# Mini-embedding add moved from the Vector engine to GpSimd in slices between sort steps, with a later load into another ring region

A Trainium2 kernel in raw Bass, reviewed for correctness before it was run.

## The reference

~~~python
import numpy as np
import jax
import jax.numpy as jnp
def _softmax(x, axis=-1):
    return jax.nn.softmax(x, axis=axis)
def _gelu(x):
    return jax.nn.gelu(x, approximate=True)
def _silu(x):
    return jax.nn.silu(x)
def _sigmoid(x):
    return jax.nn.sigmoid(x)
def _layernorm(x, axis=-1, eps=1e-05):
    m = jnp.mean(x, axis=axis, keepdims=True)
    v = jnp.var(x, axis=axis, keepdims=True)
    return (x - m) / jnp.sqrt(v + eps)
def _scatter_add(tgt, idx, src, axis=0):
    return tgt.at[idx].add(src)
def _segment_sum(src, seg, n):
    return jax.ops.segment_sum(src, seg, n)
kernel_name = 'mk_rec_standalone_d1_rec_r8_f56a24'
def setup_inputs(seed: int=0):
    np.random.seed(seed)
    _w = jnp.asarray
    def _rec_inputs():
        import jax
        import jax.numpy as jnp
        _rk = jax.random.key(seed)
        r_users = jax.random.randint(jax.random.fold_in(_rk, 1), (1024,), 19, 49991, jnp.int32)
        return r_users
    r_users = _rec_inputs()
    def _L0_rec_setup():
        import jax, jax.numpy as jnp
        import numpy as np
        NUM_USERS = 6250
        NUM_ITEMS = 12500
        N_NODES = NUM_USERS + NUM_ITEMS
        NNZ = 250000
        LATENT = 64
        MINI = 16
        N_LAYERS = 3
        BATCH = 1024
        def _propagate(all_emb, rows, cols, vals):
            acc = all_emb
            x = all_emb
            for _ in range(N_LAYERS):
                x = jax.ops.segment_sum(vals[:, None] * x[cols], rows, num_segments=N_NODES)
                acc = acc + x
            return acc / (N_LAYERS + 1)
        def _upsample_nearest(x):
            idx = jnp.arange(LATENT) * MINI // LATENT
            return x[:, idx]
        key = jax.random.key(seed)
        ks = jax.random.split(key, 10)
        return {'emb_user': 0.1 * jax.random.normal(ks[0], (NUM_USERS, LATENT), jnp.float32), 'emb_item': 0.1 * jax.random.normal(ks[1], (NUM_ITEMS, LATENT), jnp.float32), 'bias_user': jnp.zeros((NUM_USERS, 1), jnp.float32), 'bias_item': jnp.zeros((NUM_ITEMS, 1), jnp.float32), 'mm_emb_user': 0.1 * jax.random.normal(ks[2], (NUM_USERS, MINI), jnp.float32), 'mm_emb_item': 0.1 * jax.random.normal(ks[3], (NUM_ITEMS, MINI), jnp.float32), 'graph_vals': jax.random.uniform(ks[4], (NNZ,), jnp.float32) / 32.0, 'users': jax.random.randint(ks[5], (BATCH,), 0, NUM_USERS, jnp.int32), 'graph_rows': jax.random.randint(ks[6], (NNZ,), 0, N_NODES, jnp.int32), 'graph_cols': jax.random.randint(ks[7], (NNZ,), 0, N_NODES, jnp.int32)}
    _L0_rec_all = _L0_rec_setup()
    _L0_rec_in = {k: v for k, v in _L0_rec_all.items() if k in ('emb_user', 'emb_item', 'bias_user', 'bias_item', 'mm_emb_user', 'mm_emb_item', 'graph_vals', 'graph_rows', 'graph_cols')}
    del _L0_rec_all
    return {'r_users': r_users, 'L0_rec_emb_user': _L0_rec_in['emb_user'], 'L0_rec_emb_item': _L0_rec_in['emb_item'], 'L0_rec_bias_user': _L0_rec_in['bias_user'], 'L0_rec_bias_item': _L0_rec_in['bias_item'], 'L0_rec_mm_emb_user': _L0_rec_in['mm_emb_user'], 'L0_rec_mm_emb_item': _L0_rec_in['mm_emb_item'], 'L0_rec_graph_vals': _L0_rec_in['graph_vals'], 'L0_rec_graph_rows': _L0_rec_in['graph_rows'], 'L0_rec_graph_cols': _L0_rec_in['graph_cols']}
def reference(r_users, L0_rec_emb_user, L0_rec_emb_item, L0_rec_bias_user, L0_rec_bias_item, L0_rec_mm_emb_user, L0_rec_mm_emb_item, L0_rec_graph_vals, L0_rec_graph_rows, L0_rec_graph_cols):
    import jax
    import jax.numpy as jnp
    def _L0_rec_ref(emb_user, emb_item, bias_user, bias_item, mm_emb_user, mm_emb_item, graph_vals, users, graph_rows, graph_cols):
        import jax, jax.numpy as jnp
        import numpy as np
        NUM_USERS = 6250
        NUM_ITEMS = 12500
        N_NODES = NUM_USERS + NUM_ITEMS
        NNZ = 250000
        LATENT = 64
        MINI = 16
        N_LAYERS = 3
        BATCH = 1024
        def _propagate(all_emb, rows, cols, vals):
            acc = all_emb
            x = all_emb
            for _ in range(N_LAYERS):
                x = jax.ops.segment_sum(vals[:, None] * x[cols], rows, num_segments=N_NODES)
                acc = acc + x
            return acc / (N_LAYERS + 1)
        def _upsample_nearest(x):
            idx = jnp.arange(LATENT) * MINI // LATENT
            return x[:, idx]
        all_emb = jnp.concatenate([emb_user, emb_item], axis=0)
        light_out = _propagate(all_emb, graph_rows, graph_cols, graph_vals)
        all_users, all_items = (light_out[:NUM_USERS], light_out[NUM_USERS:])
        mm_all = jnp.concatenate([mm_emb_user, mm_emb_item], axis=0)
        mm_out = _propagate(mm_all, graph_rows, graph_cols, graph_vals)
        mm_users, mm_items = (mm_out[:NUM_USERS], mm_out[NUM_USERS:])
        users_emb = all_users[users] + _upsample_nearest(mm_users[users])
        items_emb = all_items + _upsample_nearest(mm_items)
        rating = users_emb @ items_emb.T
        rating = rating + bias_user[users] + bias_item.T
        return jax.nn.sigmoid(rating)
    y = _L0_rec_ref(L0_rec_emb_user, L0_rec_emb_item, L0_rec_bias_user, L0_rec_bias_item, L0_rec_mm_emb_user, L0_rec_mm_emb_item, L0_rec_graph_vals, r_users, L0_rec_graph_rows, L0_rec_graph_cols)
    return y
_drawn_inputs = setup_inputs
def setup_inputs(seed=0):
    import zlib
    import numpy as np
    out = dict(_drawn_inputs(seed))
    spreads = {'L0_rec_bias_user': (0.0, 0.44), 'L0_rec_bias_item': (0.0, 0.1)}
    factors = {'L0_rec_emb_user': 8.0,
     'L0_rec_emb_item': 8.0,
     'L0_rec_mm_emb_user': 8.0,
     'L0_rec_mm_emb_item': 8.0,
     'L0_rec_graph_vals': 8.0}
    for name, (base, spread) in spreads.items():
        noise = np.random.default_rng([zlib.crc32(name.encode()), seed]).standard_normal(out[name].shape)
        drawn = base * np.exp(spread * noise) if base else spread * noise
        out[name] = jnp.asarray(drawn.astype(out[name].dtype))
    for name, factor in factors.items():
        out[name] = (out[name] * factor).astype(out[name].dtype)
    return out
~~~

## The kernel before

This version passed the check below.

Parts that the change does not touch are left out, as marked.

~~~python
import itertools
from contextlib import ExitStack
import concourse.bass as bass
from concourse import mybir
FP32 = mybir.dt.float32
BF16 = mybir.dt.bfloat16
I32 = mybir.dt.int32
U16 = mybir.dt.uint16
U8 = mybir.dt.uint8
ALU = mybir.AluOpType
ACT = mybir.ActivationFunctionType
AX = mybir.AxisListType
P = 128
USERS, ITEMS, F, MINI = 6250, 12500, 64, 16
NODES = USERS + ITEMS
NNZ = 250000
BATCH = 1024
LAYERS = 3
TILES = -(-NODES // P)
LOG_N = 18
WIDE = (1 << LOG_N) // P
LOG_WIDE = LOG_N - 7
T = 1960
LAST_E = NNZ - (P - 1) * T
EVEN_P = (P - 1) // 16 * 16
FILL_ROW = 255 * P
LIFT = 24
SENTINEL = -float(1 << 100)
SUPERS = -(-TILES // 2)
BLOCK = 4
CHUNK = P * BLOCK
RUNS = TILES + 2
PAD = BLOCK - 1
PER_SUPER = PAD * (RUNS - 1) + CHUNK - 1
REAL = -(-(NNZ + SUPERS * PER_SUPER) // CHUNK)
DUMMIES = REAL * CHUNK - NNZ
EXTRA = DUMMIES - SUPERS * PER_SUPER
NEVER = 1.0e6
HALF = 64
ROWS_M = 3 * HALF
MWIDE = 16 * ROWS_M
CHUNKS_M = 4 * ROWS_M
SKIP = CHUNKS_M - REAL
CH0 = SKIP // 4 * 4
CHUNKS = CHUNKS_M - CH0
BODIES = CHUNKS // 16
REST = CHUNKS - BODIES * 16
HALVES = 2 * BODIES + 1
HALF_LOADS = [HALVES, HALVES - 1]
SENT_ROWS = [16 * (8 * BODIES + REST), 16 * 8 * BODIES]
DUOS = CHUNKS // 2
P0 = CH0 // 4
B_FIRST = (2 * HALF * 1024 - DUMMIES) // WIDE
B_EDGE = 2 * HALF * 1024 - DUMMIES - B_FIRST * WIDE
B_LEN = (HALF - B_FIRST) * WIDE
assert CH0 % 4 == 0 and REST == 4 and 0 < B_EDGE < WIDE
OFFSET = (SKIP - CH0) * P
RAISE = 1 << 17
SPARE = CHUNKS * P + 1
MARKS = SUPERS * (RUNS + 1)
MARK_COLS = -(-MARKS // P)
MARK_FIRST, ROW_FIRST, ROW_NEXT, DEST_AT = 10, 114, 119, 124
PIECE_P = [(P0, HALF, HALF + P0), (HALF, 2 * HALF, 0), (2 * HALF, ROWS_M, 2 * HALF)]
UB = 64
MOST_BLOCKS = (NNZ + SUPERS * (PAD * TILES + PAD)) // BLOCK
UNITS = -(-(MOST_BLOCKS + TILES * UB) // UB)
IU = 8
ITERS = -(-UNITS // IU)
ITERS += ITERS % 2
GOTS = 4
LOADS = [-(-(ITERS - g) // GOTS) for g in range(GOTS)]
UNITS = ITERS * IU
assert (ITERS - 2) % GOTS == 0
UCOLS = -(-UNITS // P)
POSTS = UNITS * UB
PARTS = 3
ROW = PARTS * BLOCK * F // 2 + BLOCK // 2
HROW = ROW // 2
assert POSTS % P == 0 and (POSTS // P) % 4 == 0
HG = 14
PAIRS = HG // 2
HIST = T // HG
assert HIST * HG == T and HIST % 2 == 0
VALUES = TILES + 1
PASSES = [(k, [j for j in range(k - 1, -1, -1) if j >= 7] if k > LOG_WIDE else [],
           [j for j in range(k - 1, -1, -1) if j < 7 or k <= LOG_WIDE]) for k in range(1, LOG_N + 1)]
PLACE_ONE = {9: 0, 10: 1, 0: 2, 1: 3, 2: 4, 3: 5, 4: 6, 5: 7, 6: 8, 7: 9, 8: 10}
PLACE_TWO = {16: 0, 17: 1, 11: 2, 12: 3, 13: 4, 14: 5, 15: 6, 9: 7, 10: 8, 7: 9, 8: 10}
STEPS, TURN = [], {}
# ... lines 90 to 95 left out
SORT_STEPS = len(STEPS)
TURNED = [sum(t <= n for t in TURN) for n in range(SORT_STEPS + 1)]
AT = [(n + TURNED[n]) % 2 for n in range(SORT_STEPS + 1)]
OWN_MASK = [t + 1 for t in TURN]
SUBS = [n - sum(m < n for m in OWN_MASK) for n in range(SORT_STEPS + 1)]
WITHIN = {2: 0, 3: 1, 4: 2, 5: 3, 6: 4, 7: 5, 8: 6, 0: 7, 1: 8}
UTILES = -(-USERS // P)
U_LANES = USERS - (UTILES - 1) * P
I_FIRST = UTILES * P - USERS
I_TILES = (NODES // P) - UTILES
I_LAST = NODES - (NODES // P) * P
SIDE = ITEMS // 2
SIDE_TILES = [(USERS + a * SIDE) // P for a in range(2)]
SIDE_LANES = [USERS + a * SIDE - t * P for a, t in enumerate(SIDE_TILES)]
SIDE_TURNS = SIDE_TILES[1] - SIDE_TILES[0] + 1
GROUPS = [(q, min(q + 4, SIDE_TURNS)) for q in range(0, SIDE_TURNS, 4)]
PIECES = [(0, 24), (24, SIDE_TURNS)]
TOT_DONE = 1 + 2 * len(PIECES)
assert SIDE_TILES[1] + SIDE_TURNS == TILES
SPLIT = 21
SPLITS = TILES // SPLIT
assert SPLITS * SPLIT == TILES
XT = PARTS * F
NB = 500
MT = BATCH // P
RATINGS = [(c, min(NB, SIDE - c)) for c in range(0, SIDE, NB)]
def build(nc, users, emb_u, emb_i, bias_u, bias_i, mm_u, mm_i, vals, rows, cols, out):
    lanes_d = nc.dram_tensor("lanes_d", [1, CHUNKS_M * CHUNK], BF16)
    dummies_d = nc.dram_tensor("dummies_d", [1, B_LEN], I32)
    marks_at = nc.dram_tensor("marks_at", [1, MARK_COLS * P], I32)
    marks_value = nc.dram_tensor("marks_value", [1, MARK_COLS * P], FP32)
    places = nc.dram_tensor("places", [SPARE + MARK_COLS * P, 1], FP32)
    lasts_d = nc.dram_tensor("lasts_d", [1, P], FP32)
    carry_d = nc.dram_tensor("carry_d", [1, P], FP32)
    dest_d = nc.dram_tensor("dest_d", [1, CHUNKS * P], I32)
    posts = nc.dram_tensor("posts", [POSTS + CHUNKS * P, ROW], FP32)
    unit_map = nc.dram_tensor("unit_map", [P, UCOLS], I32)
    user_rows = nc.dram_tensor("user_rows", [P * UTILES, F], FP32)
    out_v = out.rearrange("(p m) (a n) -> p m a n", m=MT, a=2)
    posts_flat = posts.rearrange("r w -> (r w)")
    with ExitStack() as ctx:
        def sb(name, shape, dt):
            return ctx.enter_context(nc.sbuf_tensor(name, shape, dt))
        def sem(name):
            return ctx.enter_context(nc.semaphore(name))
        store = sb("store", [P, (TILES + 1) * XT // 2], FP32)
        new = sb("new", [P, (TILES + IU - 1) * F], FP32)
        total = sb("total", [P, TILES * F], FP32)
        ring = sb("ring", [P, 10400], FP32)
        new3 = new[:, :].rearrange("p (t f) -> p t f", f=F)
        total3 = total[:, :].rearrange("p (t f) -> p t f", f=F)
        xparts = store[:, :].bitcast(BF16).rearrange("p (t x f) -> p t x f", x=PARTS, f=F)
        xflat = store[:, :].bitcast(BF16)
        keys = [store[:, b * MWIDE:(b + 1) * MWIDE] for b in range(2)]
        loads = [store[:, (2 + b) * MWIDE:(3 + b) * MWIDE] for b in range(2)]
        blank = store[:, 4 * MWIDE:4 * MWIDE + 4 * ROW]
        vals_f = loads[0][:, 0:T]
        rows_i = total[:, 0:T].bitcast(I32)
        cols_i = total[:, T:2 * T].bitcast(I32)
        hot_words = HG * (SUPERS + VALUES) // 2
        hots = [total[:, 2 * T + s * hot_words:2 * T + (s + 1) * hot_words].bitcast(BF16) for s in range(2)]
        col_b = total[:, 7028:7028 + T // 2].bitcast(BF16)
        row_b = total[:, 8008:8008 + T // 2].bitcast(BF16)
        mini = ring[:, 0:TILES * MINI].rearrange("p (t m) -> p t m", m=MINI)
        bits_a = ring[:, 2400:2400 + T].bitcast(I32)
        bits_b = ring[:, 4400:4400 + T].bitcast(I32)
        value_no = ring[:, 6400:6400 + VALUES].bitcast(BF16).rearrange("p (v c) -> p v c", c=2)
        nom_i = ring[0:SUPERS, 7500:7650].bitcast(I32)
        each_i = ring[0:SUPERS, 7660:7660 + PER_SUPER].bitcast(I32)
        run_i = ring[0:SUPERS, 8620:8620 + PAD * (RUNS - 1)].bitcast(I32)
        edge_f = ring[0:1, 9100:9100 + B_EDGE]
        edge_i = ring[0:1, 9800:9800 + EXTRA].bitcast(I32)
        def table(a, n, rows_=SUPERS):
            return total[0:rows_, a:a + n]
        W = RUNS + 1
# ... lines 171 to 191 left out
        below = total[:, 6000:6000 + UCOLS * TILES // 2].bitcast(BF16).rearrange("p (j t) -> p j t", t=TILES)
        b_raw = ring[:, 0:1024]
        b_keys = ring[:, 1024:2048]
        greater_m = [ring[:, 5000 + b * MWIDE // 2:5000 + (b + 1) * MWIDE // 2] for b in range(2)]
        greater = [ring[:, 5000 + b * 1024:6024 + b * 1024] for b in range(2)]
        bits_m = total[:, 0:MWIDE].bitcast(I32)
        lanes_b = total[:, MWIDE:MWIDE + MWIDE // 2].bitcast(BF16)
# ... lines 199 to 203 left out
        super_d = sb("super_d", [1, CHUNKS], I32)
        unit_off = ring[0:1, 3000:3000 + P * UCOLS].bitcast(I32)
        slot_off = sb("slot_off", [1, P * UCOLS], I32)
        first_off = sb("first_off", [1, P * UCOLS // IU], I32)
        idx = [ring[:, b * 1024:(b + 1) * 1024].bitcast(BF16) for b in range(2)]
        hot = [ring[:, 2048 + s * 1024:3072 + s * 1024].bitcast(BF16).rearrange("p (k e) -> p k e", k=2) for s in range(2)]
        msg = ring[:, 4096:4096 + 16 * ROW].rearrange("p (s w) -> p s w", w=ROW)
        halves_m = ring[:, 4096:4096 + 16 * ROW].bitcast(BF16).rearrange("p (q w) -> p q w", w=2 * HROW)
        msg_parts = halves_m[:, :, 0:2 * PARTS * F].rearrange("p q (x w) -> p x q w", x=PARTS)
# ... lines 213 to 259 left out
        psum = ctx.enter_context(nc.psum_tensor("psum", [P, 8, 512], FP32))
# ... lines 261 to 396 left out
        MSTEPS_HIGH = [16, 15, 14, 13, 12, 11, 10, 9]
        MSTEPS_LOW = [8, 7, 6, 5, 4, 3, 2, 1, 0]
        TURNS = 2 * (LOG_N - LOG_WIDE)
        KEY_SORTED = SORT_STEPS + 4 * TURNS
        KEY_M1 = KEY_SORTED + 6
        KEY_HIGH = KEY_M1 + 2 + len(MSTEPS_HIGH)
        KEY_M2 = KEY_HIGH + 6
        KEY_LOW = KEY_M2 + len(MSTEPS_LOW)
        KEY_M3 = KEY_LOW + 6
        LOAD_HIGH = SORT_STEPS + 2 + len(MSTEPS_HIGH)
        LOAD_LOW = LOAD_HIGH + len(MSTEPS_LOW)
# ... lines 408 to 413 left out
        AT_SORTED = AT[SORT_STEPS]
        SUBS_SORTED = SUBS[SORT_STEPS] - SORT_STEPS - 2
        MASKS_SORTED = SUBS[SORT_STEPS]
        AT_M1 = 1 - AT_SORTED
        AT_HIGH = (AT_M1 + 1 + len(MSTEPS_HIGH)) % 2
        AT_M2 = 1 - AT_HIGH
        AT_LOW = (AT_M2 + len(MSTEPS_LOW)) % 2
        AT_M3 = 1 - AT_LOW
        MERGES = [(SORT_STEPS + 2 + q, j, 2, KEY_M1 + 2 + q, (AT_M1 + 1 + q) % 2) for q, j in enumerate(MSTEPS_HIGH)]
        MERGES += [(LOAD_HIGH + q, j, 1, KEY_M2 + q, (AT_M2 + q) % 2) for q, j in enumerate(MSTEPS_LOW)]
        AHEADS = SORT_STEPS + 1 + len(MSTEPS_HIGH) + len(MSTEPS_LOW)
        block = ctx.enter_context(nc.Block())
        @block.sync
        def _(sp):
            sp.wait_ge(s_blank, 1)
            for a, b in ((0, EVEN_P), (EVEN_P, P - 1)):
                sp.dma_start(rows_i[a:b, :], rows[a * T:b * T].rearrange("(p t) -> p t", t=T)).then_inc(s_rows, 16)
            sp.dma_start(rows_i[P - 1:P, 0:LAST_E], rows[(P - 1) * T:NNZ].rearrange("(p t) -> p t", p=1)).then_inc(s_rows, 16)
            sp.wait_ge(s_blank, 2)
            for a, b in ((0, EVEN_P), (EVEN_P, P - 1)):
                sp.dma_start(cols_i[a:b, :], cols[a * T:b * T].rearrange("(p t) -> p t", t=T)).then_inc(s_cols, 16)
            sp.dma_start(cols_i[P - 1:P, 0:LAST_E], cols[(P - 1) * T:NNZ].rearrange("(p t) -> p t", p=1)).then_inc(s_cols, 16)
            sp.wait_ge(s_blank, 4)
            for dst, ue, ie, s in ((new3, emb_u, emb_i, s_emb), (mini, mm_u, mm_i, s_mini)):
                sp.dma_start(dst[:, 0:UTILES - 1, :], ue[0:(UTILES - 1) * P, :].rearrange("(t p) f -> p t f", p=P)).then_inc(s, 16)
                sp.dma_start(dst[0:U_LANES, UTILES - 1, :], ue[(UTILES - 1) * P:USERS, :]).then_inc(s, 16)
                sp.dma_start(dst[U_LANES:P, UTILES - 1, :], ie[0:I_FIRST, :]).then_inc(s, 16)
                sp.dma_start(dst[:, UTILES:UTILES + I_TILES, :], ie[I_FIRST:I_FIRST + I_TILES * P, :].rearrange("(t p) f -> p t f", p=P)).then_inc(s, 16)
                sp.dma_start(dst[0:I_LAST, TILES - 1, :], ie[I_FIRST + I_TILES * P:ITEMS, :]).then_inc(s, 16)
            sp.wait_ge(s_blank, 5)
            sp.dma_start(places[0:CHUNKS * P, :].rearrange("(p c) o -> p (c o)", p=P), blank[:, 0:CHUNKS]).then_inc(s_noplaces, 16)
            per = POSTS // P // 4
            posts_v = posts[0:POSTS, :].rearrange("(p k r) w -> p k (r w)", p=P, r=4)
            for a, b in ((0, per // 4), (per // 4, per // 2), (per // 2, 3 * per // 4), (3 * per // 4, per)):
                sp.dma_start(posts_v[:, a:b, :], blank.rearrange("p (o w) -> p o w", o=1).broadcast_to([P, b - a, 4 * ROW])).then_inc(s_zeroed, 16)
            sp.wait_ge(s_uword, 1)
            sp.dma_start(unit_map[:, :], unit_word[:, :]).then_inc(s_umap, 16)
            sp.wait_ge(s_umap, 16)
            sp.dma_start(unit_off[0:1, :], unit_map.rearrange("(o p) j -> o (p j)", o=1)).then_inc(s_uoff, 16)
            sp.wait_ge(s_dkeys, 2)
            sp.dma_start(dummies_d[0:1, 0:B_EDGE], edge_f.bitcast(I32)).then_inc(s_dkout, 16)
            sp.dma_start(dummies_d[0:1, B_EDGE:B_EDGE + SUPERS * PER_SUPER].rearrange("o (c e) -> (o c) e", e=PER_SUPER), key_n).then_inc(s_dkout, 16)
            sp.dma_start(dummies_d[0:1, B_LEN - EXTRA:B_LEN], edge_i).then_inc(s_dkout, 16)
            sp.wait_ge(s_dkout, 48)
            halves = dummies_d.rearrange("o (p h e) -> (o p) h e", h=2, e=1024)
            for h in range(2):
                sp.dma_start(b_raw.bitcast(I32)[h * HALF + B_FIRST:(h + 1) * HALF, :], halves[:, h, :]).then_inc(s_bload, 16)
            sp.wait_ge(s_tabled, 1)
            sp.dma_start(marks_at[0:1, 0:MARKS].rearrange("o (s w) -> (o s) w", w=W), mark_at_i[:, :]).then_inc(s_tabout, 16)
            sp.dma_start(marks_value[0:1, 0:MARKS].rearrange("o (s w) -> (o s) w", w=W), mark_value).then_inc(s_tabout, 16)
            sp.dma_start(marks_at[0:1, MARKS:], spare_i[:, :]).then_inc(s_tabout, 16)
            sp.dma_start(marks_value[0:1, MARKS:], zeros[0:1, 0:MARK_COLS * P - MARKS]).then_inc(s_tabout, 16)
            sp.wait_ge(s_tabout, 64)
            sp.dma_start(spot_i[:, :], marks_at.rearrange("o (p k) -> (o p) k", p=P)).then_inc(s_tabin, 16)
            sp.dma_start(spot_v, marks_value.rearrange("o (p k) -> (o p) k", p=P)).then_inc(s_tabin, 16)
            sp.wait_ge(s_placed, 16 * MARK_COLS)
            sp.dma_start(marked, places[0:CHUNKS * P, :].rearrange("(p c) o -> p (c o)", p=P)).then_inc(s_marked, 16)
# ... lines 471 to 482 left out
            for q in range(4):
                c = slice(q * CHUNKS // 4, (q + 1) * CHUNKS // 4)
                sp.dma_start(dest_m[:, c], dest_v[:, c], allow_slow_non_contiguous=True).then_inc(s_dest, 16)
            sp.wait_ge(s_lanes, 1)
# ... lines 487 to 493 left out
            for layer in range(LAYERS):
# ... lines 495 to 497 left out
                def lanes(i, h, n):
                    for b in range(n // 4):
                        sp.wait_ge(s_hots, i * 8 + (layer * DUOS + h * 4 + b * 2 + 2))
                        sp.sem_inc(s_sppace, 1)
                        sp.dma_start(idx[b], lanes_d[0:1, bass.ds(i * (16 * CHUNK) + (CH0 + h * 8 + b * 4) * CHUNK, 4 * CHUNK)].broadcast_to([P, 4 * CHUNK])).then_inc(s_idx[b], 16)
                with sp.Fori(0, BODIES) as i:
                    for h in range(2):
# ... lines 505 to 508 left out
                def load(i, g):
                    t = i * GOTS + (layer * ITERS + g)
                    sp.wait_ge(s_unit, t + 1)
                    sp.sem_inc(s_sppace, 1)
                    sp.dma_start(got[g], posts_flat[bass.ds(i * (GOTS * IU * UB * ROW) + g * IU * UB * ROW, IU * UB * ROW)].rearrange(
                        "(u p w) -> p u w", u=IU, w=HROW)).then_inc(s_got[g], 16)
# ... lines 515 to 519 left out
            bias_rows = bias_i.rearrange("(a o n) -> a o n", a=2, o=1)
            sp.dma_start(item_bias[0], bias_rows[0].broadcast_to([P, SIDE])).then_inc(s_bias[0], 16)
            sp.wait_ge(s_tot, 1)
            sp.dma_start(user_rows.rearrange("(p t) f -> p (t f)", p=P), user_sums).then_inc(s_urows, 16)
            sp.wait_ge(s_tot, TOT_DONE)
            sp.dma_start(item_bias[1], bias_rows[1].broadcast_to([P, SIDE])).then_inc(s_bias[1], 16)
            for j, (c, w) in enumerate(RATINGS):
                for m in range(MT):
# ... lines 528 to 532 left out
        def _(act):
            act.wait_ge(s_blank, 3)
            for a, b in ((0, EVEN_P), (EVEN_P, P - 1)):
                act.dma_start(vals_f[a:b, :], vals[a * T:b * T].rearrange("(p t) -> p t", t=T)).then_inc(s_vals, 16)
            act.dma_start(vals_f[P - 1:P, 0:LAST_E], vals[(P - 1) * T:NNZ].rearrange("(p t) -> p t", p=1)).then_inc(s_vals, 16)
            act.dma_start(who[:, :], users.rearrange("(p m) -> p m", m=MT)).then_inc(s_who, 16)
            def ahead(n):
                if n:
                    act.wait_ge(s_load, n)
                else:
                    act.wait_ge(s_vals, 48)
                    act.wait_ge(s_blank, 4)
                if TURNED[n]:
                    act.wait_ge(s_lturn, 4 * TURNED[n])
# ... lines 547 to 596 left out
            for n in range(len(MSTEPS_LOW)):
                ahead_m(LOAD_HIGH + n, (AT_M2 + n) % 2)
                if n + 1 < len(MSTEPS_LOW):
                    mask_m(LOAD_HIGH + n + 1)
            act.wait_ge(s_load, LOAD_LOW)
            for b in range(6):
                act.wait_ge(s_turned, TN_M3 + 6 + b + 1)
                nc.scalar.activation(loads[AT_M3][:, b * 512:(b + 1) * 512], psum[:, 6 + b % 2, :], ACT.Copy).then_inc(s_lturn, 1)
            act.wait_ge(s_decoded, 1)
            act.wait_ge(s_x0, 1)
            act.wait_ge(s_zeroed, 64)
            def cast_one(layer, q):
                a, b = q * SPLIT, (q + 1) * SPLIT
                nc.scalar.activation(xparts[:, a:b, 0, :], new3[:, a:b, :], ACT.Copy).then_inc(s_x1, 1)
            def cast_two(layer, q):
                a, b = q * SPLIT, (q + 1) * SPLIT
                act.wait_ge(s_xr, layer * SPLITS + q + 1)
                nc.scalar.activation(xparts[:, a:b, 1, :], rest[q % 2], ACT.Copy).then_inc(s_x2, 1)
            for layer in range(LAYERS):
# ... lines 616 to 652 left out
            for g in range(len(GROUPS)):
                act.wait_ge(s_turns, g + 1)
                copy_side(lambda to, of: nc.scalar.activation(to, of, ACT.Copy), 0, g).then_inc(s_side[0], 1)
            act.wait_ge(s_uemb, 16 * MT)
            nc.scalar.activation(ustage, who_emb.rearrange("p m (o f) -> p m o f", o=1).broadcast_to([P, MT, 2, F]),
                                 ACT.Copy, scale=1.0 / (LAYERS + 1) ** 2).then_inc(s_ustage, 1)
            act.wait_ge(s_whobias, 16 * MT)
            for j, (c, w) in enumerate(RATINGS):
                for m in range(MT):
                    act.wait_ge(s_biased, j * MT + m + 1)
                    nc.scalar.activation(rated[:, m, :, 0:w], rated[:, m, :, 0:w], ACT.Sigmoid,
                                         bias=who_bias[:, m:m + 1]).then_inc(s_sig, 1)
        @block.gpsimd
        def _(pool):
            pool.iota(iota_i[:, :], pattern=[[1, RUNS]], base=0, channel_multiplier=0).then_inc(s_const, 1)
            pool.iota(lane_i[:, :], pattern=[[1, 1]], base=0, channel_multiplier=1).then_inc(s_const, 1)
            pool.iota(unit_no[:, :], pattern=[[1, UCOLS]], base=0, channel_multiplier=UCOLS).then_inc(s_const, 1)
            pool.iota(nom_i[:, 0:RUNS], pattern=[[PAD, RUNS]], base=0, channel_multiplier=PER_SUPER).then_inc(s_const, 1)
            pool.iota(nom_i[:, RUNS:RUNS + 1], pattern=[[1, 1]], base=PER_SUPER, channel_multiplier=PER_SUPER).then_inc(s_const, 1)
            pool.iota(each_i, pattern=[[1, PER_SUPER]], base=0, channel_multiplier=PER_SUPER).then_inc(s_const, 1)
            pool.iota(run_i.rearrange("p (r e) -> p r e", e=PAD), pattern=[[1, RUNS - 1], [0, PAD]], base=256 * (1 + LIFT),
                      channel_multiplier=256).then_inc(s_const, 1)
            pool.memset(edge_f, SENTINEL).then_inc(s_const, 1)
            pool.memset(blank, 0.0).then_inc(s_const, 1)
            def greater_of(n):
                k, j, way = STEPS[n]
                low, high = pair(keys[AT[n]], j, way)
                if n:
                    pool.wait_ge(s_key, n + 4 * TURNED[n])
                if j == k - 1 and k <= LOG_WIDE:
                    pool.wait_ge(s_flipped, k)
                if SUBS[n] >= 2:
                    pool.wait_ge(s_mask, SUBS[n] - 1)
                nc.gpsimd.tensor_tensor(greater[SUBS[n] % 2].rearrange("p (a c) -> p a c", c=low[0].shape[2]), low[0], high[0],
                                        ALU.subtract).then_inc(s_greater, 1)
            for n in range(SORT_STEPS):
                if n not in OWN_MASK:
                    greater_of(n)
                if n == MARK_FIRST - 1:
                    pool.iota(order_i, pattern=[[1, CHUNKS]], base=-OFFSET - RAISE, channel_multiplier=CHUNKS).then_inc(s_orders, 1)
                    pool.wait_ge(s_noplaces, 16)
                    pool.wait_ge(s_tabin, 32)
                k = n - MARK_FIRST
                if 0 <= k < MARK_COLS:
                    pool.indirect_dma_start(
                        out=places[:, :], out_offset=bass.IndirectOffsetOnAxis(ap=spot_i[:, k:k + 1], axis=0),
                        in_=spot_v[:, k:k + 1], in_offset=None).then_inc(s_placed, 16)
            for n, j, way, keyed, at in MERGES:
                low, high = merged(keys[at], j, way)
                pool.wait_ge(s_key, keyed)
                pool.wait_ge(s_mask, n - 2 - SORT_STEPS + MASKS_SORTED + 1)
                done = 0
                for a, b in zip(low, high):
                    size = a.shape[1] * a.shape[2]
                    last = nc.gpsimd.tensor_tensor(greater_m[n % 2][:, done:done + size].rearrange("p (a c) -> p a c", c=a.shape[2]), a, b, ALU.subtract)
                    done += size
                last.then_inc(s_greater, 1)
            pool.wait_ge(s_zeroed, 64)
            for layer in range(LAYERS):
                done = layer * CHUNKS
                def scatter(i, chunks):
                    for n in range(chunks):
                        h, c = n // 8, n % 8
                        if n % 2 == 0:
                            pool.wait_ge(s_msg, i * 8 + (layer * DUOS + n // 2 + 1))
                        pool.sem_inc(s_pace, 1)
                        pool.indirect_dma_start(
                            out=posts[:, :], out_offset=bass.IndirectOffsetOnAxis(ap=dring[:, h, c:c + 1], axis=0),
                            in_=msg[:, n, :], in_offset=None).then_inc(s_scat[h], 16)
                with pool.Fori(0, BODIES) as i:
                    scatter(i, 16)
                scatter(BODIES, REST)
                pool.wait_ge(s_taken, (layer + 1) * SPLITS)
                pool.memset(new[:, :], 0.0).then_inc(s_clean, 1)
            pool.wait_ge(s_whoidx, 1)
            for m in range(MT):
                pool.indirect_dma_start(
                    out=who_bias[:, m:m + 1], out_offset=None, in_=bias_u[:, :],
                    in_offset=bass.IndirectOffsetOnAxis(ap=who_i[:, 0, m:m + 1], axis=0)).then_inc(s_whobias, 16)
            pool.wait_ge(s_urows, 16)
            for m in range(MT):
                pool.indirect_dma_start(
                    out=who_emb[:, m, :], out_offset=None, in_=user_rows[:, :],
                    in_offset=bass.IndirectOffsetOnAxis(ap=who_i[:, 3, m:m + 1], axis=0)).then_inc(s_uemb, 16)
        @block.vector
        def _(dve):
            chain = [0]
            def link(ins):
                chain[0] += 1
                ins.then_inc(s_dve, 1)
                dve.wait_ge(s_dve, chain[0])
            nc.vector.memset(rows_i[96:P, LAST_E:T], FILL_ROW).then_inc(s_blank, 1)
            nc.vector.memset(cols_i[96:P, LAST_E:T], 0).then_inc(s_blank, 1)
            nc.vector.memset(loads[0][:, T:WIDE], 0.0)
            nc.vector.memset(loads[0][96:P, LAST_E:T], 0.0).then_inc(s_blank, 1)
            nc.vector.memset(new3[:, TILES - 1, :], 0.0)
            nc.vector.memset(mini[:, TILES - 1, :], 0.0).then_inc(s_blank, 1)
            nc.vector.memset(zeros[:, :], 0.0)
            nc.vector.memset(nothing[:, :], 0.0)
            nc.vector.memset(xparts[:, TILES, :, :], 0.0)
            nc.vector.memset(edge_i, ((SUPERS + LIFT) << 23) | ((RUNS - 1) << 15))
            link(nc.vector.memset(ones_f[:, :], 1.0))
            dve.wait_ge(s_const, 9)
            dve.sem_inc(s_blank, 1)
            nc.vector.tensor_copy(lane_f[:, 0:1], lane_i[:, :])
            nc.vector.tensor_copy(iota_r[:, :], iota_i[:, :])
            nc.vector.tensor_copy(iota_l[:, :], iota_i[:, 0:P])
            nc.vector.tensor_copy(value_no[:, :, :], iota_i[:, 0:VALUES].rearrange("p (v o) -> p v o", o=1).broadcast_to([P, VALUES, 2]))
            nc.vector.tensor_scalar(place_i[:, 0:1], lane_i[:, :], 2, None, ALU.logical_shift_right)
            link(nc.vector.tensor_scalar(place_i[:, 1:2], lane_i[:, :], 3, 5, ALU.bitwise_and, ALU.logical_shift_left))
# ... lines 763 to 765 left out
            nc.vector.tensor_scalar(earlier[:, :], iota_l[:, 0:SUPERS], lane_f[:, 0:1], None, ALU.is_gt).then_inc(s_ready, 1)
            nc.vector.tensor_copy(wide_lane[:, :, :], iota_l[:, :].rearrange("p (l o) -> p l o", o=1).broadcast_to([P, P, 2]))
            nc.vector.tensor_scalar(lane_f[:, 1:2], lane_f[:, 0:1], float(P), None, ALU.add)
            nc.vector.tensor_scalar(late[:, :], lane_f[:, 0:1], float(SUPERS - 1), NEVER, ALU.is_equal, ALU.mult)
# ... lines 770 to 788 left out
            def hot_group(i, s, first):
# ... lines 790 to 793 left out
                for x, a, n in ((0, 0, SUPERS), (1, split, VALUES)):
                    last = nc.vector.tensor_tensor(hots[s][:, a:a + n * HG].rearrange("p (g v c) -> p g v c", g=PAIRS, c=2),
                                                   of[x].broadcast_to([P, PAIRS, n, 2]),
                                                   value_no[:, 0:n, :].rearrange("p (o v) c -> p o v c", o=1).broadcast_to([P, PAIRS, n, 2]),
                                                   ALU.is_equal)
                last.then_inc(s_hot, 1)
# ... lines 800 to 808 left out
            nc.vector.tensor_scalar(real, bits_b, 8, 23, ALU.logical_shift_right, ALU.logical_shift_left)
            nc.vector.tensor_scalar(bits_b, bits_b, 255, 7, ALU.bitwise_and, ALU.logical_shift_left)
            link(nc.vector.tensor_scalar(bits_a, rows_i, float(P), None, ALU.add))
            link(nc.vector.tensor_tensor(real, real, bits_b, ALU.bitwise_or))
            nc.vector.tensor_scalar(bits_b, bits_a, 7, 15, ALU.logical_shift_right, ALU.logical_shift_left)
            link(nc.vector.tensor_scalar(bits_a, bits_a, P - 1, None, ALU.bitwise_and))
            link(nc.vector.tensor_tensor(bits_a, bits_a, bits_b, ALU.bitwise_or))
            link(nc.vector.tensor_tensor(real, real, bits_a, ALU.bitwise_or))
            nc.vector.memset(keys[0][:, T:WIDE], SENTINEL)
            dve.wait_ge(s_emb, 16 * 5)
            dve.wait_ge(s_mini, 16 * 5)
            new4 = new[:, 0:TILES * F].rearrange("p (t r) -> p t r", r=F // MINI)
            small = mini.rearrange("p t (f o) -> p (t f) o", o=1)
            nc.vector.tensor_tensor(new4, new4, small.broadcast_to([P, TILES * MINI, F // MINI]), ALU.add).then_inc(s_x0, 1)
            dve.wait_ge(s_hotused, HIST)
            link(nc.vector.memset(incl, 0.0))
            nc.vector.memset(cum, 0.0)
            link(nc.vector.tensor_tensor_scan(incl[:, 0:TILES], joint, zeros[0:SUPERS, 0:TILES], 0.0, ALU.add, ALU.add))
            nc.vector.tensor_copy(cum[:, 2:TILES + 2], incl[:, 0:TILES])
            nc.vector.tensor_copy(cum[:, RUNS:W], incl[:, TILES - 1:TILES])
            nc.vector.tensor_copy(nom, nom_i)
            nc.vector.tensor_copy(run_f[:, 0:PAD * (RUNS - 1)], run_i)
            link(nc.vector.tensor_copy(each, each_i))
            dve.sem_inc(s_sums, 1)
            dve.wait_ge(s_above, 1)
            link(nc.vector.tensor_scalar(cum, cum, above, None, ALU.add))
# ... lines 835 to 844 left out
            body = PAD * (RUNS - 1)
            nc.vector.tensor_tensor(key_f[:, 0:body].rearrange("p (r e) -> p r e", e=PAD),
                                    taken[:, 1:RUNS].rearrange("p (r o) -> p r o", o=1).broadcast_to([SUPERS, RUNS - 1, PAD]),
                                    each[:, 0:body].rearrange("p (r e) -> p r e", e=PAD), ALU.is_le)
            link(nc.vector.tensor_scalar(key_f[:, body:], each[:, body:], taken[:, RUNS:W], float(256 - (RUNS - 1)), ALU.is_ge, ALU.mult))
            nc.vector.tensor_tensor(key_f[:, 0:body], key_f[:, 0:body], run_f[:, 0:body], ALU.add)
            link(nc.vector.tensor_scalar(key_f[:, body:], key_f[:, body:], edges[0:SUPERS, 0:1], None, ALU.add))
            link(nc.vector.tensor_copy(key_n, key_f))
            nc.vector.tensor_scalar(key_n, key_n, 15, None, ALU.logical_shift_left).then_inc(s_dkeys, 1)
            dve.wait_ge(s_x0, 1)
            nc.vector.memset(b_raw, SENTINEL).then_inc(s_dkeys, 1)
            dve.wait_ge(s_perrow, 1)
            link(nc.vector.tensor_scalar(units_i, per_tile, float(UB - 1), None, ALU.add))
            link(nc.vector.tensor_scalar(units_i, units_i, UB.bit_length() - 1, None, ALU.logical_shift_right))
            link(nc.vector.tensor_scalar(units, units_i, 1.0, None, ALU.max))
            link(nc.vector.tensor_tensor_scan(upto, units, zeros[:, 0:TILES], 0.0, ALU.add, ALU.add))
            link(nc.vector.tensor_tensor(base, upto, units, ALU.subtract))
            nc.vector.memset(delta, float(POSTS + OFFSET))
            link(nc.vector.scalar_tensor_tensor(blocks[:, 0:TILES], base[0:SUPERS, :], float(UB), ahead_p, ALU.mult, ALU.add))
# ... lines 864 to 875 left out
            nc.vector.tensor_copy(mark_at_i, mark_at).then_inc(s_tabled, 1)
            n_b = unit_no[:, :].rearrange("p (j o) -> p j o", o=1).broadcast_to([P, UCOLS, TILES])
            u_b = upto.rearrange("p (o t) -> p o t", o=1).broadcast_to([P, UCOLS, TILES])
            link(nc.vector.tensor_tensor(below, u_b, n_b, ALU.is_le))
            link(nc.vector.tensor_reduce(unit_tile[:, :], below, AX.X, ALU.add))
# ... lines 881 to 956 left out
            def move_values(n):
# ... lines 958 to 972 left out
                else:
                    m = m.rearrange("p a (o c) -> p a o c", o=1).broadcast_to([P, WIDE // 2 // c, 2, c])
                nc.vector.copy_predicated(to, m, of).then_inc(s_load, 1)
            def bring(n):
                dve.wait_ge(s_greater, SUBS[n])
# ... lines 978 to 1029 left out
            for b in range(6):
                dve.wait_ge(s_turned, TN_M1 + b + 1)
                of, to = psum[:, 6 + b % 2, :], keys[AT_M1][:, b * 512:(b + 1) * 512]
                if b < 4:
                    of, to = bank_natural(of), to.rearrange("p (q z m) -> p q z m", q=4, z=4)
                nc.vector.tensor_scalar(to, of, -1.0 if b < 4 else 1.0, None, ALU.mult).then_inc(s_key, 1)
            a, b = AT_M1, 1 - AT_M1
            n = SORT_STEPS
# ... lines 1038 to 1112 left out
            nc.vector.tensor_tensor(slot_off[:, :].rearrange("o (i u) -> o i u", u=IU), offs,
                                    offs[:, :, 0:1].broadcast_to([1, P * UCOLS // IU, IU]), ALU.subtract).then_inc(s_slots, 1)
            dve.wait_ge(s_slots, 1)
            def keep_rest(layer, q):
                a, b = q * SPLIT, (q + 1) * SPLIT
                dve.wait_ge(s_x1, layer * SPLITS + q + 1)
                if q >= 2:
                    dve.wait_ge(s_x3, layer * SPLITS + q - 1)
                nc.vector.tensor_tensor(rest[q % 2], new3[:, a:b, :], xparts[:, a:b, 0, :], ALU.subtract).then_inc(s_xr, 1)
            def take(layer, q):
                a, b = q * SPLIT, (q + 1) * SPLIT
                if layer == 0:
                    nc.vector.tensor_copy(total3[:, a:b, :], new3[:, a:b, :]).then_inc(s_taken, 1)
                else:
                    nc.vector.tensor_tensor(total3[:, a:b, :], total3[:, a:b, :], new3[:, a:b, :], ALU.add).then_inc(s_taken, 1)
            def third_part(layer, q):
                a, b = q * SPLIT, (q + 1) * SPLIT
# ... lines 1130 to 1132 left out
            for layer in range(LAYERS):
# ... lines 1134 to 1194 left out
                def add(i, s, at_t):
# ... lines 1196 to 1198 left out
                    tiles = new[:, bass.ds(at_t, IU * F)]
                    nc.vector.tensor_tensor(tiles, tiles, psum[:, s % 2, :], ALU.add).then_inc(s_add, 1)
                def tiles_at(first, n):
                    return nc.values_load_multi_w_load_instructions(
# ... lines 1203 to 1214 left out
            dve.wait_ge(s_add, LAYERS * ITERS + 2)
            nc.vector.tensor_tensor(user_sums, total[:, 0:UTILES * F], new[:, 0:UTILES * F], ALU.add).then_inc(s_tot, 1)
            for p, e in PIECES:
                for a in range(2):
                    tiles = slice(SIDE_TILES[a] + p, SIDE_TILES[a] + e)
                    nc.vector.tensor_tensor(sides[:, p:e, a, :], total3[:, tiles, :], new3[:, tiles, :], ALU.add).then_inc(s_tot, 1)
            for g in range(len(GROUPS)):
                dve.wait_ge(s_turns, g + 1)
# ... lines 1223 to 1404 left out
_INS = ["r_users", "L0_rec_emb_user", "L0_rec_emb_item", "L0_rec_bias_user", "L0_rec_bias_item",
        "L0_rec_mm_emb_user", "L0_rec_mm_emb_item", "L0_rec_graph_vals", "L0_rec_graph_rows",
        "L0_rec_graph_cols"]
def kernel(**inputs):
# ... lines 1409 to 1414 left out
    for name in _INS:
# ... lines 1416 to 1419 left out
        args.append(nc.dram_tensor(name, a.shape, _mybir.dt.from_np(a.dtype), kind="ExternalInput").ap())
    args.append(nc.dram_tensor("out", (BATCH, ITEMS), _mybir.dt.float32, kind="ExternalOutput").ap())
# ... lines 1422 to 1425 left out
~~~

## The change

The change takes the upsampled mini-embedding addition off the Vector engine's start-up path and gives it to GpSimd, which does it in small tile groups between late sort steps. The mini rows move to a ring region just past the `greater` buffers and load after the dummy keys, so `b_raw` no longer waits for the addition. The last, partly filled tile is handled on its valid partitions only, so the mini buffer needs no zero fill. ScalarE waits for all slices before it casts the layer-0 embeddings.

~~~diff
--- before.py
+++ after.py
@@ -58,8 +58,10 @@
 RAISE = 1 << 17
 SPARE = CHUNKS * P + 1
 MARKS = SUPERS * (RUNS + 1)
 MARK_COLS = -(-MARKS // P)
+SMALL, SMALL_FIRST = 6, 128
+SMALLS = (TILES - 1) // SMALL
 MARK_FIRST, ROW_FIRST, ROW_NEXT, DEST_AT = 10, 114, 119, 124
 PIECE_P = [(P0, HALF, HALF + P0), (HALF, 2 * HALF, 0), (2 * HALF, ROWS_M, 2 * HALF)]
 UB = 64
 MOST_BLOCKS = (NNZ + SUPERS * (PAD * TILES + PAD)) // BLOCK
@@ -155,9 +157,9 @@
         hot_words = HG * (SUPERS + VALUES) // 2
         hots = [total[:, 2 * T + s * hot_words:2 * T + (s + 1) * hot_words].bitcast(BF16) for s in range(2)]
         col_b = total[:, 7028:7028 + T // 2].bitcast(BF16)
         row_b = total[:, 8008:8008 + T // 2].bitcast(BF16)
-        mini = ring[:, 0:TILES * MINI].rearrange("p (t m) -> p t m", m=MINI)
+        mini = ring[:, 7048:7048 + TILES * MINI].rearrange("p (t m) -> p t m", m=MINI)
         bits_a = ring[:, 2400:2400 + T].bitcast(I32)
         bits_b = ring[:, 4400:4400 + T].bitcast(I32)
         value_no = ring[:, 6400:6400 + VALUES].bitcast(BF16).rearrange("p (v c) -> p v c", c=2)
         nom_i = ring[0:SUPERS, 7500:7650].bitcast(I32)
@@ -433,14 +435,15 @@
             for a, b in ((0, EVEN_P), (EVEN_P, P - 1)):
                 sp.dma_start(cols_i[a:b, :], cols[a * T:b * T].rearrange("(p t) -> p t", t=T)).then_inc(s_cols, 16)
             sp.dma_start(cols_i[P - 1:P, 0:LAST_E], cols[(P - 1) * T:NNZ].rearrange("(p t) -> p t", p=1)).then_inc(s_cols, 16)
             sp.wait_ge(s_blank, 4)
-            for dst, ue, ie, s in ((new3, emb_u, emb_i, s_emb), (mini, mm_u, mm_i, s_mini)):
+            def rows_of(dst, ue, ie, s):
                 sp.dma_start(dst[:, 0:UTILES - 1, :], ue[0:(UTILES - 1) * P, :].rearrange("(t p) f -> p t f", p=P)).then_inc(s, 16)
                 sp.dma_start(dst[0:U_LANES, UTILES - 1, :], ue[(UTILES - 1) * P:USERS, :]).then_inc(s, 16)
                 sp.dma_start(dst[U_LANES:P, UTILES - 1, :], ie[0:I_FIRST, :]).then_inc(s, 16)
                 sp.dma_start(dst[:, UTILES:UTILES + I_TILES, :], ie[I_FIRST:I_FIRST + I_TILES * P, :].rearrange("(t p) f -> p t f", p=P)).then_inc(s, 16)
                 sp.dma_start(dst[0:I_LAST, TILES - 1, :], ie[I_FIRST + I_TILES * P:ITEMS, :]).then_inc(s, 16)
+            rows_of(new3, emb_u, emb_i, s_emb)
             sp.wait_ge(s_blank, 5)
             sp.dma_start(places[0:CHUNKS * P, :].rearrange("(p c) o -> p (c o)", p=P), blank[:, 0:CHUNKS]).then_inc(s_noplaces, 16)
             per = POSTS // P // 4
             posts_v = posts[0:POSTS, :].rearrange("(p k r) w -> p k (r w)", p=P, r=4)
@@ -457,8 +460,9 @@
             sp.wait_ge(s_dkout, 48)
             halves = dummies_d.rearrange("o (p h e) -> (o p) h e", h=2, e=1024)
             for h in range(2):
                 sp.dma_start(b_raw.bitcast(I32)[h * HALF + B_FIRST:(h + 1) * HALF, :], halves[:, h, :]).then_inc(s_bload, 16)
+            rows_of(mini, mm_u, mm_i, s_mini)
             sp.wait_ge(s_tabled, 1)
             sp.dma_start(marks_at[0:1, 0:MARKS].rearrange("o (s w) -> (o s) w", w=W), mark_at_i[:, :]).then_inc(s_tabout, 16)
             sp.dma_start(marks_value[0:1, 0:MARKS].rearrange("o (s w) -> (o s) w", w=W), mark_value).then_inc(s_tabout, 16)
             sp.dma_start(marks_at[0:1, MARKS:], spare_i[:, :]).then_inc(s_tabout, 16)
@@ -602,9 +606,9 @@
             for b in range(6):
                 act.wait_ge(s_turned, TN_M3 + 6 + b + 1)
                 nc.scalar.activation(loads[AT_M3][:, b * 512:(b + 1) * 512], psum[:, 6 + b % 2, :], ACT.Copy).then_inc(s_lturn, 1)
             act.wait_ge(s_decoded, 1)
-            act.wait_ge(s_x0, 1)
+            act.wait_ge(s_x0, SMALLS + 1)
             act.wait_ge(s_zeroed, 64)
             def cast_one(layer, q):
                 a, b = q * SPLIT, (q + 1) * SPLIT
                 nc.scalar.activation(xparts[:, a:b, 0, :], new3[:, a:b, :], ACT.Copy).then_inc(s_x1, 1)
@@ -684,11 +688,24 @@
                 if SUBS[n] >= 2:
                     pool.wait_ge(s_mask, SUBS[n] - 1)
                 nc.gpsimd.tensor_tensor(greater[SUBS[n] % 2].rearrange("p (a c) -> p a c", c=low[0].shape[2]), low[0], high[0],
                                         ALU.subtract).then_inc(s_greater, 1)
+            def small_added(p):
+                rows_p = P
+                tiles = slice(p * SMALL, (p + 1) * SMALL)
+                if p == 0:
+                    pool.wait_ge(s_emb, 16 * 5)
+                    pool.wait_ge(s_mini, 16 * 5)
+                if p == SMALLS:
+                    rows_p, tiles = I_LAST, slice(TILES - 1, TILES)
+                to = new3[0:rows_p, tiles, :].rearrange("p t (m r) -> p (t m) r", r=F // MINI)
+                of = mini[0:rows_p, tiles, :].rearrange("p t (m o) -> p (t m) o", o=1)
+                nc.gpsimd.tensor_tensor(to, to, of.broadcast_to(list(to.shape)), ALU.add).then_inc(s_x0, 1)
             for n in range(SORT_STEPS):
                 if n not in OWN_MASK:
                     greater_of(n)
+                if 0 <= n - SMALL_FIRST <= SMALLS:
+                    small_added(n - SMALL_FIRST)
                 if n == MARK_FIRST - 1:
                     pool.iota(order_i, pattern=[[1, CHUNKS]], base=-OFFSET - RAISE, channel_multiplier=CHUNKS).then_inc(s_orders, 1)
                     pool.wait_ge(s_noplaces, 16)
                     pool.wait_ge(s_tabin, 32)
@@ -745,9 +762,9 @@
             nc.vector.memset(cols_i[96:P, LAST_E:T], 0).then_inc(s_blank, 1)
             nc.vector.memset(loads[0][:, T:WIDE], 0.0)
             nc.vector.memset(loads[0][96:P, LAST_E:T], 0.0).then_inc(s_blank, 1)
             nc.vector.memset(new3[:, TILES - 1, :], 0.0)
-            nc.vector.memset(mini[:, TILES - 1, :], 0.0).then_inc(s_blank, 1)
+            dve.sem_inc(s_blank, 1)
             nc.vector.memset(zeros[:, :], 0.0)
             nc.vector.memset(nothing[:, :], 0.0)
             nc.vector.memset(xparts[:, TILES, :, :], 0.0)
             nc.vector.memset(edge_i, ((SUPERS + LIFT) << 23) | ((RUNS - 1) << 15))
@@ -814,13 +831,8 @@
             link(nc.vector.tensor_scalar(bits_a, bits_a, P - 1, None, ALU.bitwise_and))
             link(nc.vector.tensor_tensor(bits_a, bits_a, bits_b, ALU.bitwise_or))
             link(nc.vector.tensor_tensor(real, real, bits_a, ALU.bitwise_or))
             nc.vector.memset(keys[0][:, T:WIDE], SENTINEL)
-            dve.wait_ge(s_emb, 16 * 5)
-            dve.wait_ge(s_mini, 16 * 5)
-            new4 = new[:, 0:TILES * F].rearrange("p (t r) -> p t r", r=F // MINI)
-            small = mini.rearrange("p t (f o) -> p (t f) o", o=1)
-            nc.vector.tensor_tensor(new4, new4, small.broadcast_to([P, TILES * MINI, F // MINI]), ALU.add).then_inc(s_x0, 1)
             dve.wait_ge(s_hotused, HIST)
             link(nc.vector.memset(incl, 0.0))
             nc.vector.memset(cum, 0.0)
             link(nc.vector.tensor_tensor_scan(incl[:, 0:TILES], joint, zeros[0:SUPERS, 0:TILES], 0.0, ALU.add, ALU.add))
@@ -850,9 +862,8 @@
             nc.vector.tensor_tensor(key_f[:, 0:body], key_f[:, 0:body], run_f[:, 0:body], ALU.add)
             link(nc.vector.tensor_scalar(key_f[:, body:], key_f[:, body:], edges[0:SUPERS, 0:1], None, ALU.add))
             link(nc.vector.tensor_copy(key_n, key_f))
             nc.vector.tensor_scalar(key_n, key_n, 15, None, ALU.logical_shift_left).then_inc(s_dkeys, 1)
-            dve.wait_ge(s_x0, 1)
             nc.vector.memset(b_raw, SENTINEL).then_inc(s_dkeys, 1)
             dve.wait_ge(s_perrow, 1)
             link(nc.vector.tensor_scalar(units_i, per_tile, float(UB - 1), None, ALU.add))
             link(nc.vector.tensor_scalar(units_i, units_i, UB.bit_length() - 1, None, ALU.logical_shift_right))
~~~

## The check

The check is the build for the chip, then a run in the instruction-level simulator with its race detector on. The run must end, and the outputs must be finite and agree with the reference within bounds. The ways it can end:

A. it passes
B. a data race: two accesses to the same memory (SBUF, PSUM or DRAM) that nothing orders, a PSUM bank conflict among them
C. a semaphore race: a wait that different increments can meet, or an increment or clear that is not ordered with a wait and can change what the wait sees
D. deadlock or hang: instructions wait on each other for ever, whether the build finds the cycle, the simulator stops, or the run times out
E. NaN or inf turns up in an output or on the way
F. wrong values: finite, but they differ from the reference by more than the check allows
G. a read of memory that was never written or still holds another tile's data, or an access out of bounds
H. the build refuses the kernel: no space, an operand or instruction that the hardware rules do not allow, or a check of the builder such as low-precision accumulation
I. the chip stops the program with an error

## The review, before the run

**Tile coverage of the split add (least trusted).** NODES = 18750 gives TILES = 147, which agrees with `SPLITS * SPLIT == TILES` (7 × 21). `SMALLS = (TILES - 1) // SMALL` is 146 // 6 = 24.
- Calls run for p = 0..24. For p < 24, `slice(p * SMALL, (p + 1) * SMALL)` covers tiles 0..143.
- At p == 24, `rows_p, tiles = I_LAST, slice(TILES - 1, TILES)` covers tile 146 only.
- Tiles 144 and 145 are never added. The floor division drops a remainder of 2, and no assert demands divisibility. The removed Vector instruction covered all TILES tiles.

Nodes 18432..18687, which are items 12182..12437, therefore enter layer 0 without their mini part. They also propagate that error. The missing term is about 0.8/4 = 0.2 per mini column, each repeated four times. Against the user vectors this shifts logits by roughly 0.8, so sigmoids in 256 output columns are off by more than 0.1. The values stay finite.

**`s_blank` count 4.** The memset of `mini` that carried the increment is now `dve.sem_inc(s_blank, 1)`, directly after the unlinked `nc.vector.memset(new3[:, TILES - 1, :], 0.0)`. SP's `wait_ge(s_blank, 4)` releases the DMA into `dst[0:I_LAST, TILES - 1, :]`, which overlaps that memset on 62 partitions.
- The Trainium skill's PSUM page says a sequencer-only increment can fire before earlier engine work completes.
- If the detector models this, the overlap is a write-write race. The early increment could also satisfy `wait_ge(s_blank, 1)`.
- The later `dve.sem_inc(s_blank, 1)` and `dve.sem_inc(s_sums, 1)` on this engine follow a `link`; this one does not.
- If the simulator orders `sem_inc` behind earlier Vector work, nothing is reported here.

**Ring region 7048..9400.**
- `greater` ends at 7048, so it is disjoint.
- `nom_i`, `each_i` and `run_i` (7500..9064) overlap. They are copied to float tables before the `s_dkeys` increments, and SP waits for `s_dkeys` 2 before the mini load.
- `edge_f` spans 9100..9756 (B_EDGE = 656). Its DMA is covered by `wait_ge(s_dkout, 48)`.
- `edge_i` starts at 9800 and is clear.
- `greater_m[1]` (6536..8072) overlaps, but GpSimd itself writes it in the merges. Those wait on Vector results that follow later GpSimd subtractions.
- `msg` overlaps only in the layers, much later.
- Some ring definitions are not shown and remain a small risk.

**`b_raw`.** Dropping `dve.wait_ge(s_x0, 1)` is safe, because the mini rows have left ring columns 0..2352.

**Counts.**
- `s_x0` receives 25 GpSimd increments, and ScalarE waits for `SMALLS + 1` = 25.
- `s_mini` and `s_emb` each receive 5 × 16 and are waited at 80.
- The sort has 18·19/2 = 171 steps, so calls at steps 128..152 all happen. They lie outside the `OWN_MASK` test.

**Deadlock.** SP issues the mini rows before waiting on `s_tabled`. Its earlier waits come from Vector work that no longer needs `s_mini`. GpSimd waits for the mini rows only at step 128. No cycle appears.

**Uninitialised reads.** The last tile reads only `mini[0:62]`, which the DMA wrote. Rows 62..127 of `new3`'s last tile stay zero from the memset.

**Shapes and operands.** `(t m)` is contiguous in both views. r = 4 reproduces the reference's index f // 4. All operands are fp32 in SBUF, so GpSimd may touch them.

**Layer hand-over.** ScalarE casts after the 25 slices, and the Vector residual waits on `s_x1`, so later readers follow the add.

The missing tiles are certain from arithmetic. What is uncertain is whether the detector stops the run earlier at the bare `sem_inc`.

A 3%, B 24%, C 10%, D 2%, E 1%, F 56%, G 2%, H 1%, I 1%.

Forecast: F.

## The result

The version failed with a semaphore race.

~~~text
SemaphoreRace: SP (I-53) waits for semaphore $101 s_blank >= 1, which can be met by DVE (I-3881) (incremented it to 1) and also by DVE (I-3886) (incremented it to 4): on hardware the wait may pass after either.
~~~

## The repair

A later version passed the same check. Against the failing version:

~~~diff
--- before.py
+++ after.py
@@ -54,19 +54,19 @@
 B_EDGE = 2 * HALF * 1024 - DUMMIES - B_FIRST * WIDE
 B_LEN = (HALF - B_FIRST) * WIDE
 assert CH0 % 4 == 0 and REST == 4 and 0 < B_EDGE < WIDE
 OFFSET = (SKIP - CH0) * P
 RAISE = 1 << 17
 SPARE = CHUNKS * P + 1
 MARKS = SUPERS * (RUNS + 1)
 MARK_COLS = -(-MARKS // P)
 SMALL, SMALL_FIRST = 6, 128
-SMALLS = (TILES - 1) // SMALL
+SMALLS = -(-(TILES - 1) // SMALL)
 MARK_FIRST, ROW_FIRST, ROW_NEXT, DEST_AT = 10, 114, 119, 124
 PIECE_P = [(P0, HALF, HALF + P0), (HALF, 2 * HALF, 0), (2 * HALF, ROWS_M, 2 * HALF)]
 UB = 64
 MOST_BLOCKS = (NNZ + SUPERS * (PAD * TILES + PAD)) // BLOCK
 UNITS = -(-(MOST_BLOCKS + TILES * UB) // UB)
 IU = 8
 ITERS = -(-UNITS // IU)
 ITERS += ITERS % 2
 GOTS = 4
@@ -685,19 +685,19 @@
                     pool.wait_ge(s_key, n + 4 * TURNED[n])
                 if j == k - 1 and k <= LOG_WIDE:
                     pool.wait_ge(s_flipped, k)
                 if SUBS[n] >= 2:
                     pool.wait_ge(s_mask, SUBS[n] - 1)
                 nc.gpsimd.tensor_tensor(greater[SUBS[n] % 2].rearrange("p (a c) -> p a c", c=low[0].shape[2]), low[0], high[0],
                                         ALU.subtract).then_inc(s_greater, 1)
             def small_added(p):
                 rows_p = P
-                tiles = slice(p * SMALL, (p + 1) * SMALL)
+                tiles = slice(p * SMALL, min((p + 1) * SMALL, TILES - 1))
                 if p == 0:
                     pool.wait_ge(s_emb, 16 * 5)
                     pool.wait_ge(s_mini, 16 * 5)
                 if p == SMALLS:
                     rows_p, tiles = I_LAST, slice(TILES - 1, TILES)
                 to = new3[0:rows_p, tiles, :].rearrange("p t (m r) -> p (t m) r", r=F // MINI)
                 of = mini[0:rows_p, tiles, :].rearrange("p t (m o) -> p (t m) o", o=1)
                 nc.gpsimd.tensor_tensor(to, to, of.broadcast_to(list(to.shape)), ALU.add).then_inc(s_x0, 1)
             for n in range(SORT_STEPS):
@@ -756,20 +756,19 @@
             chain = [0]
             def link(ins):
                 chain[0] += 1
                 ins.then_inc(s_dve, 1)
                 dve.wait_ge(s_dve, chain[0])
             nc.vector.memset(rows_i[96:P, LAST_E:T], FILL_ROW).then_inc(s_blank, 1)
             nc.vector.memset(cols_i[96:P, LAST_E:T], 0).then_inc(s_blank, 1)
             nc.vector.memset(loads[0][:, T:WIDE], 0.0)
             nc.vector.memset(loads[0][96:P, LAST_E:T], 0.0).then_inc(s_blank, 1)
-            nc.vector.memset(new3[:, TILES - 1, :], 0.0)
-            dve.sem_inc(s_blank, 1)
+            nc.vector.memset(new3[:, TILES - 1, :], 0.0).then_inc(s_blank, 1)
             nc.vector.memset(zeros[:, :], 0.0)
             nc.vector.memset(nothing[:, :], 0.0)
             nc.vector.memset(xparts[:, TILES, :, :], 0.0)
             nc.vector.memset(edge_i, ((SUPERS + LIFT) << 23) | ((RUNS - 1) << 15))
             link(nc.vector.memset(ones_f[:, :], 1.0))
             dve.wait_ge(s_const, 9)
             dve.sem_inc(s_blank, 1)
             nc.vector.tensor_copy(lane_f[:, 0:1], lane_i[:, :])
             nc.vector.tensor_copy(iota_r[:, :], iota_i[:, :])
~~~

## Which parts matter

Each of these was run through the same check:

- only the part of the repair at lines 63 to 63 (from `SMALLS = (TILES - 1) // SMALL`) of the failing version: was refused by the build ("IndexError: slice (Some(144), Some(150), None) for dimension 1 is out of range [0, 147] for [128, 147, 16] /   line 1433, in kernel: build(nc, *args) /   line 669, in build: @block.gpsimd")
- only the part of the repair at lines 694 to 694 (from `tiles = slice(p * SMALL, (p + 1) * SMALL)`) of the failing version: failed with a semaphore race, as before
- only the part of the repair at lines 765 to 766 (from `nc.vector.memset(new3[:, TILES - 1, :], 0.0)`) of the failing version: gave wrong values ("output 0 (1024, 12500): relative error 5.258e-02 (under 2e-2 is asked for); farthest at (128, 12341): 0.24922317266464233 for 0.9586418271064758")
- the repair without its part at lines 63 to 63 (from `SMALLS = (TILES - 1) // SMALL`) of the failing version: gave wrong values ("output 0 (1024, 12500): relative error 5.258e-02 (under 2e-2 is asked for); farthest at (128, 12341): 0.24922317266464233 for 0.9586418271064758")
- the repair without its part at lines 694 to 694 (from `tiles = slice(p * SMALL, (p + 1) * SMALL)`) of the failing version: was refused by the build ("IndexError: slice (Some(144), Some(150), None) for dimension 1 is out of range [0, 147] for [128, 147, 16] /   line 1432, in kernel: build(nc, *args) /   line 669, in build: @block.gpsimd")
- the repair without its part at lines 765 to 766 (from `nc.vector.memset(new3[:, TILES - 1, :], 0.0)`) of the failing version: failed with a semaphore race, as before

## Why

**The fault.** The change took the fourth `s_blank` increment off a Vector memset and made it a bare `dve.sem_inc(s_blank, 1)`. It follows `nc.vector.memset(new3[:, TILES - 1, :], 0.0)`, which has no increment of its own, and no wait stands between the two.

The Vector stream opens with six instructions, in this order:
1. the memset of `rows_i`, which increments `s_blank`;
2. the memset of `cols_i`, which increments it;
3. the memset of `loads[0][:, T:WIDE]`, which does not;
4. the memset of `loads[0][96:P, LAST_E:T]`, which increments it;
5. the memset of `new3`, which does not;
6. the `sem_inc`.

If I-3881 is the first of these and the numbers run on, I-3886 is the sixth. That fits "incremented it to 1" and "incremented it to 4".

The increments on the memsets fire when the memsets complete. A sequencer-only increment waits only until earlier instructions have been dispatched, as the Trainium skill's PSUM page states. So the `sem_inc` may land while the `rows_i` memset is still running and take the semaphore from 0 to 1. SP's first instruction, `sp.wait_ge(s_blank, 1)`, then passes on the wrong increment. That is the ambiguity the tool reports.

By the same reasoning the waits for 2 and 3 could pass one increment early, and the wait for 4 could pass before the `new3` memset completes, since none of the first four increments reports that memset. The message shows only the wait for 1.

**The part that removes it.** The repair writes `nc.vector.memset(new3[:, TILES - 1, :], 0.0).then_inc(s_blank, 1)`. The fourth increment now fires on completion of a memset that stands behind the others in the same engine. This is a cure and does not merely silence the check: value 1 again means that `rows_i` is filled, and value 4 that the last tile of `new3` is zeroed before the DMA writes its first `I_LAST` partitions. The part runs decide it. The repair without lines 765 to 766 failed with the same race. Those lines alone took the race away.

**A second fault behind it.** Lines 765 to 766 alone gave wrong values, with the farthest element at (128, 12341). Item 12341 is node 6250 + 12341 = 18591, which lies in tile 145. `SMALLS = (TILES - 1) // SMALL` is 146 // 6 = 24. The general slices therefore end at tile 143, the last call handles tile 146 alone, and tiles 144 and 145 never get their mini part.

Lines 63 and 694 repair that together:
- The ceiling gives SMALLS = 25, so the call at p = 24 covers what was left out.
- Without the `min`, that call slices 144 to 150 on 147 tiles, and the build refuses it with the IndexError shown.
- The `min` without the ceiling changes nothing, since the largest general end is then 144.

Neither line touches the semaphore race. ScalarE's `act.wait_ge(s_x0, SMALLS + 1)` follows the new count by itself, from 25 to 26.

**Not settled.** No run shows whether the detector would also have reported a data race on `rows_i` or `new3`, because it stopped at the semaphore.

## On a chip

Yes, it could do harm: an early pass lets SP load `rows_i` while its memset is still running, and the memset can then overwrite loaded edge rows in partitions 96 to 126, columns 1080 to 1959, with `FILL_ROW`. That a sequencer-only increment may fire before earlier engine work completes rests on the skill's PSUM page, and the overlap rests on the code. How often the timing would allow it is not shown.

## The review in hindsight

The review named the cause and chose another letter. It quoted the bare `sem_inc`, gave the right rule, and wrote "The early increment could also satisfy `wait_ge(s_blank, 1)`", which is almost the tool's message. It then gave C 10% and F 56%.

The step that went wrong is "If the simulator orders `sem_inc` behind earlier Vector work, nothing is reported here." The forecast gave that escape the most weight, although the check runs a race detector and the review had just stated that hardware gives no such order.

It also put the memory overlap on `new3` (B, 24%) above the semaphore. Yet the wait it had named, for 1, is SP's very first. That comes long before any output exists to compare, so a semaphore race that the detector reports there surfaces ahead of wrong values.

The missing tiles 144 and 145 were worked out correctly: the run with only the semaphore line repaired gave wrong values in an item of tile 145. They were the second fault to appear.

## What to carry to other kernels

When an increment moves from an engine instruction to a bare sequencer increment, list every increment of that semaphore and ask of each wait, the lowest threshold included, whether the bare one can arrive first. Keep the increment on the instruction whose completion it reports or on a later engine instruction of the same engine, or put a wait on that work or an explicit drain before the bare one. When one whole-range instruction is split into slices with a special tail, add up the slices: a floor division here left two tiles out, and a ceiling without a clamp ran past the end. When two faults are found, judge which one the check reaches first: here the race was reported, and the wrong values showed only once it was repaired.
